# Windowed attention with sinks and routed low-rank feed-forward, both layer-normalised

A Trainium2 kernel in raw Bass for eight cores, and a series of changes to it. Each change is traced through the code, then its result is given.

Each of eight cores handles 1024 rows plus a 512-row halo, looping over 16 head pairs and, within a pair, two halves `n` of four steps `c`. A step issues the score matmuls into `psS`, adds the bias and takes a minimum on VectorE, exponentiates on ScalarE, transposes the probabilities on TensorE and later multiplies them by V. Projection matmuls are Python generators in `Feed`, which interleaves them with the steps by counting columns against a `debt`. Weights are cast to bf16 by DMAs on the GpSimd queue, and spent slots of weights, input and attention buffers are reused for the residual tiles `R1`, for the `WT` blocks and for all `WO` blocks but the first. `Plan.put` gives every marked instruction a semaphore token, and the `after` lists and the `own` wait are what order engines, DMAs and slot reuse.

## The inputs

The reference program's inputs, by name, type and shape, before any split over the cores:

~~~text
L0_attn_x: float32 [1, 8192, 2048]
L0_attn_Wq: float32 [2048, 2048]
L0_attn_Wk: float32 [2048, 2048]
L0_attn_Wv: float32 [2048, 2048]
L0_attn_Wo: float32 [2048, 2048]
L0_attn_dog_params: float32 [32, 7]
L0_attn_sinks: float32 [32]
L0_ffn_weight: float32 [2048, 2048]
L0_ffn_lora_A: float32 [8, 16, 2048]
L0_ffn_lora_B: float32 [8, 2048, 16]
L0_ffn_router_w: float32 [8, 2048]
~~~

## The kernel

This version passes the check below.

~~~python
import numpy as np
import contextlib
import collections
import concourse.bass as bass
import concourse.mybir as mybir
from concourse.bass_utils import run_bass_kernel_spmd
F32 = mybir.dt.float32
BF16 = mybir.dt.bfloat16
ALU = mybir.AluOpType
ACT = mybir.ActivationFunctionType
NCORES = 8
DM = 2048
TOWN = 1024
TALL = 1536
NPAIR = 16
NI = 16
BIG = 1.0e30
HUGE = 3.0e38
EPS = 1e-5
SCALE = 64 ** -0.5
SQ2 = float(np.sqrt(2.0))
GW = 768
ENGINE_SEM = {"T": "sT", "V": "sV", "S": "sS", "G": "sG"}
DMA_RING = {"Y": [f"dY{i}" for i in range(12)], "G": [f"dG{i}" for i in range(8)]}
ALL_SEMS = list(ENGINE_SEM.values()) + DMA_RING["Y"] + DMA_RING["G"]
class Plan:
    def __init__(self):
        self.queue = {e: [] for e in "TVSGY"}
        self.value = {s: 0 for s in ALL_SEMS}
        self.waited = {e: {} for e in "TVSGY"}
        self.turn = {"Y": 0, "G": 0}
    def put(self, eng, fn, after=(), mark=False, dma=False, own=None):
        after = [t for t in after if t is not None]
        signal = None
        if dma:
            ring = DMA_RING[eng]
            sem = ring[self.turn[eng] % len(ring)]
            self.turn[eng] += 1
            if self.value[sem]:
                after.append((sem, self.value[sem]))
            self.value[sem] += 16
            signal = (sem, 16)
        elif mark:
            sem = ENGINE_SEM[eng]
            self.value[sem] += 1
            signal = (sem, 1)
        waits = [own] if own else []
        for s, v in after:
            if eng == "T" and s == "sT":
                continue
            if self.waited[eng].get(s, 0) < v:
                self.waited[eng][s] = v
                waits.append((s, v))
        self.queue[eng].append((fn, waits, signal))
        return (signal[0], self.value[signal[0]]) if signal else None
    def emit(self, block, sems):
        def runner(items):
            def run(eng):
                for fn, waits, signal in items:
                    for s, v in waits:
                        eng.wait_ge(sems[s], v)
                    ins = fn(eng)
                    if signal is not None:
                        ins.then_inc(sems[signal[0]], signal[1])
            return run
        block.tensor(runner(self.queue["T"]))
        block.vector(runner(self.queue["V"]))
        block.scalar(runner(self.queue["S"]))
        block.gpsimd(runner(self.queue["G"]))
        block.sync(runner(self.queue["Y"]))
class Feed:
    def __init__(self):
        self.work = collections.deque()
        self.debt = 0.0
    def add(self, name, gen):
        self.work.append((name, gen))
    def one(self):
        try:
            self.debt -= next(self.work[0][1])
        except StopIteration:
            self.work.popleft()
    def run(self, cols):
        self.debt += cols
        while self.work and self.debt > 0:
            self.one()
        if not self.work:
            self.debt = 0.0
    def until(self, names):
        while any(name in names for name, _ in self.work):
            self.one()
    def drain(self):
        while self.work:
            self.one()
        self.debt = 0.0
def build_program(nc):
    x_in = nc.dram_tensor("xt", [3 * 128, NI * 512], F32, kind="ExternalInput")
    xr_in = nc.dram_tensor("xr", [TOWN, DM], F32, kind="ExternalInput")
    wq_in = nc.dram_tensor("wq", [NPAIR * 128, NI * 128], F32, kind="ExternalInput")
    wk_in = nc.dram_tensor("wk", [NPAIR * 128, NI * 128], F32, kind="ExternalInput")
    wv_in = nc.dram_tensor("wv", [8 * 128, NI * 256], F32, kind="ExternalInput")
    wo_in = nc.dram_tensor("wo", [4 * 128, NI * 512], F32, kind="ExternalInput")
    wt_in = nc.dram_tensor("wt", [4 * 128, NI * 512], F32, kind="ExternalInput")
    ar_in = nc.dram_tensor("ar", [128, NI * 136], F32, kind="ExternalInput")
    bt_in = nc.dram_tensor("bt", [128, DM], F32, kind="ExternalInput")
    dog_in = nc.dram_tensor("dog", [32, 8], F32, kind="ExternalInput")
    snk_in = nc.dram_tensor("snk", [128, 32], F32, kind="ExternalInput")
    cid_in = nc.dram_tensor("cid", [32, 4], F32, kind="ExternalInput")
    y_out = nc.dram_tensor("y", [TOWN, DM], F32, kind="ExternalOutput")
    g_dram = nc.dram_tensor("gscr", [2 * 32, GW], F32, kind="Internal")
    NB = 106400
    sb = nc.alloc_sbuf_tensor("sb", [128, NB], BF16)
    sf = sb.bitcast(F32)
    NF = NB // 2
    top = [0]
    def take(n):
        off = top[0]
        top[0] += (n + 15) // 16 * 16
        assert top[0] <= NB, top[0]
        return off
    XT = [take(8192) for _ in range(3)]
    AT = take(16384)
    WO0 = take(8192)
    LATE0 = top[0]
    WK, WQ = [0, 0], [0, 0]
    WK[0], WQ[0] = take(2048), take(2048)
    WK[1], WQ[1] = take(2048), take(2048)
    WV = [take(4096) for _ in range(2)]
    LATE1 = top[0]
    KT = [take(1536) for _ in range(2)]
    QT = [take(1024) for _ in range(2)]
    VS = [take(3072) for _ in range(2)]
    PB = [take(642) for _ in range(6)]
    PT = [[take(2560) for _ in range(2)] for _ in range(2)]
    BI = [[take(2 * 642) for _ in range(2)] for _ in range(2)]
    HB = [[take(2 * 512) for _ in range(2)] for _ in range(2)]
    SX = [take(2 * 642) for _ in range(4)]
    LATE2 = top[0]
    IDB = take(128)
    NSK = take(2 * 32)
    STA = [take(2 * 8) for _ in range(4)]
    LNS = [take(2 * 32) for _ in range(8)]
    DGP = SX[3]
    SETUP = PT[0][0]
    WO = [WO0] + XT
    R1 = [WV[0], WK[0], WV[1], WK[1]] + [LATE1 + 4096 * t for t in range(4)]
    WT = [LATE1 + 16384, WO0, XT[0], XT[1]]
    ART = LATE1 + 16384 + 8192
    BTT = ART + 2176
    YB = [BTT + 2048, BTT + 4096]
    SCX = [YB[1] + 2048 + 128 * k for k in range(4)]
    SCT = [SCX[3] + 128 + 128 * k for k in range(8)]
    RTS = [SCT[7] + 128 + 128 * k for k in range(2)]
    assert LATE0 + 16384 <= LATE1 and RTS[1] + 128 <= LATE2
    def b(off, *dims, row=0, rows=128):
        return bass.AP(sb, row * NB + off, [[NB, rows]] + [list(d) for d in dims])
    def f(off, *dims, row=0, rows=128):
        return bass.AP(sf, row * NF + off // 2, [[NF, rows]] + [list(d) for d in dims])
    ctx = contextlib.ExitStack()
    psP = [ctx.enter_context(nc.psum_tensor(f"psP{i}", [128, 512], F32)) for i in range(3)]
    psT = [ctx.enter_context(nc.psum_tensor(f"psT{i}", [128, 1024], BF16)) for i in range(2)]
    psS = ctx.enter_context(nc.psum_tensor("psS", [128, 1536], F32))
    HEAD = (0, 768)
    sems = {s: ctx.enter_context(nc.semaphore(s)) for s in ALL_SEMS}
    def p(t, off, *dims, row=0, rows=128):
        pitch = 1536 if t is psS else 1024 if t is psT[0] or t is psT[1] else 512
        return bass.AP(t, row * pitch + off, [[pitch, rows]] + [list(d) for d in dims])
    plan = Plan()
    put = plan.put
    def load_cast(dst, src, row0, cols, width, after=(), c0=0):
        return put("G", lambda g: g.dma_start(
            out=b(dst, [1, width]),
            in_=bass.AP(src, row0 * cols + c0, [[cols, 128], [1, width]])),
            after=after, dma=True)
    wk_tok, wq_tok, wv_tok = {}, {}, {}
    wk_done, wq_done, wv_done = {}, {}, {}
    x_tok = [[None] * 4 for _ in range(3)]
    def load_wk(pr):
        wk_tok[pr] = load_cast(WK[pr % 2], wk_in, pr * 128, NI * 128, 2048,
                               after=[wk_done.get(pr - 2)])
    def load_wq(pr):
        wq_tok[pr] = load_cast(WQ[pr % 2], wq_in, pr * 128, NI * 128, 2048,
                               after=[wq_done.get(pr - 2)])
    def load_wv(g):
        wv_tok[g] = load_cast(WV[g % 2], wv_in, g * 128, NI * 256, 4096,
                              after=[wv_done.get(g - 2)])
    def load_x(blk):
        for q in range(4):
            x_tok[blk][q] = load_cast(XT[blk] + q * 2048, x_in, blk * 128, NI * 512, 2048,
                                      c0=q * 2048)
    t_dog = put("Y", lambda y: y.dma_start(out=f(DGP, [1, 8], rows=32), in_=dog_in.ap()),
                dma=True)
    t_cid = put("Y", lambda y: y.dma_start(out=f(DGP + 16, [1, 4], rows=32), in_=cid_in.ap()),
                dma=True)
    t_snk = put("Y", lambda y: y.dma_start(out=f(NSK, [1, 32]), in_=snk_in.ap()), dma=True)
    load_wk(0)
    load_x(0)
    load_wv(0)
    load_x(1)
    load_wq(0)
    regs = {}
    def fill_zero(g):
        regs["zero"] = g.alloc_register("fillzero")
        return g.reg_mov(regs["zero"], 0.0)
    put("G", fill_zero)
    t_i0 = put("G", lambda g: g.memset(b(IDB, [1, 128]), 1.0), mark=True)
    t_id = put("G", lambda g: g.affine_select(
        b(IDB, [1, 128]), b(IDB, [1, 128]), [[-1, 128]], ALU.is_equal, regs["zero"],
        base=0, channel_multiplier=1), after=[t_i0], mark=True)
    DST, TA, TB, GG, GH = [SETUP + 2 * GW * k for k in range(5)]
    t_dst = put("G", lambda g: g.iota(f(DST, [1, GW], rows=32), [[-1, GW]], base=639,
                                      channel_multiplier=0,
                                      allow_small_or_imprecise_dtypes=True), mark=True)
    load_wk(1)
    load_x(2)
    load_wq(1)
    load_wv(1)
    def col(k, n=1, step=1):
        return f(DGP + 2 * k, [step, n], rows=32)
    def vop(fn, *after):
        return put("V", fn, after=after, mark=True)
    def sop(fn, *after):
        return put("S", fn, after=after, mark=True)
    t_neg = vop(lambda v: v.tensor_scalar_mul(f(NSK, [1, 32]), f(NSK, [1, 32]), -1.0), t_snk)
    z = col(1, 2, 3)
    mu = col(2, 2, 3)
    az, ez, dz, eq, lz, sp, ac, nb_, na1, ncc, flg = (
        col(12, 2), col(14, 2), col(16, 2), col(18, 2), col(20, 2), col(22, 2), col(24, 2),
        col(26, 2), col(28), col(29), col(30))
    t = vop(lambda v: v.tensor_scalar_mul(az, z, -1.0), t_dog)
    t = vop(lambda v: v.tensor_tensor(az, az, z, ALU.min), t)
    t = sop(lambda s: s.activation(ez, az, ACT.Exp), t)
    t = vop(lambda v: v.tensor_scalar_add(dz, ez, 1.0), t)
    tl = sop(lambda s: s.activation(lz, dz, ACT.Ln), t)
    t = vop(lambda v: v.tensor_scalar_add(dz, dz, -1.0), t, tl)
    t = vop(lambda v: v.tensor_single_scalar(eq, dz, 0.0, ALU.is_equal), t)
    t = vop(lambda v: v.tensor_tensor(dz, dz, eq, ALU.add), t)
    t = vop(lambda v: v.tensor_tensor(lz, lz, eq, ALU.add), t, tl)
    t = vop(lambda v: v.reciprocal(dz, dz), t)
    t = vop(lambda v: v.tensor_tensor(lz, lz, dz, ALU.mult), t)
    t = vop(lambda v: v.tensor_tensor(lz, lz, ez, ALU.mult), t)
    t = vop(lambda v: v.scalar_tensor_tensor(out=sp, in0=z, scalar=0.0, in1=lz,
                                             op0=ALU.max, op1=ALU.add), t)
    t = vop(lambda v: v.tensor_scalar_mul(sp, sp, SQ2), t)
    t = vop(lambda v: v.reciprocal(ac, sp), t)
    t_ab = vop(lambda v: v.scalar_tensor_tensor(out=nb_, in0=mu, scalar=-1.0, in1=ac,
                                                op0=ALU.mult, op1=ALU.mult), t)
    t_n1 = vop(lambda v: v.tensor_scalar_mul(na1, col(0), -1.0), t_dog)
    t_n2 = vop(lambda v: v.tensor_scalar_mul(ncc, col(6), -1.0), t_dog)
    t_fl = vop(lambda v: v.tensor_scalar(flg, col(8), 0.0, BIG, ALU.is_equal, ALU.mult), t_cid)
    def row(off, c0=0, n=GW):
        return f(off + 2 * c0, [1, n], rows=32)
    t1 = sop(lambda s: s.activation(row(TA), row(DST), ACT.Square, bias=col(26),
                                    scale=col(24)), t_dst, t_ab)
    t1 = sop(lambda s: s.activation(row(TA), row(TA), ACT.Exp, scale=-1.0), t1)
    t2 = sop(lambda s: s.activation(row(TB), row(DST), ACT.Square, bias=col(27),
                                    scale=col(25)), t_dst, t_ab)
    t2 = sop(lambda s: s.activation(row(TB), row(TB), ACT.Exp, scale=-1.0), t2)
    t = vop(lambda v: v.tensor_scalar(row(GG), row(TA), na1, ncc, ALU.mult, ALU.add),
            t1, t_n1, t_n2)
    t = vop(lambda v: v.scalar_tensor_tensor(out=row(GG), in0=row(TB), scalar=col(3),
                                             in1=row(GG), op0=ALU.mult, op1=ALU.add), t, t2)
    t = vop(lambda v: v.memset(row(GG, 0, 128), BIG), t)
    t = vop(lambda v: v.memset(row(GG, 640, GW - 640), BIG), t)
    t_gh = vop(lambda v: v.tensor_scalar(row(GH), row(GG), flg, None, ALU.add), t, t_fl)
    t_g = [put("Y", lambda y, k=k: y.dma_start(
        out=bass.AP(g_dram, k * 32 * GW, [[GW, 32], [1, GW]]), in_=row([GG, GH][k])),
        after=[t_gh], dma=True) for k in range(2)]
    t_pz = [vop(lambda v, k=k: v.memset(p(psS, HEAD[k] + 640, [1, 1]), 0.0)) for k in range(2)]
    bias_tok, halo_tok = {}, {}
    ttr_last, ttr_halo_last, sink_tok = {}, {}, {}
    def load_bias(pr):
        for hh in range(2):
            h = 2 * pr + hh
            sink_tok[pr, hh] = put("S", lambda s, h=h, pr=pr, hh=hh: s.activation(
                f(BI[pr % 2][hh] + 2 * 640, [1, 1]), f(NSK + 2 * h, [1, 1]), ACT.Copy),
                after=[t_neg, ttr_last.get(pr - 2)], mark=True)
            bias_tok[pr, hh] = put("Y", lambda y, h=h, pr=pr, hh=hh: y.dma_start(
                out=f(BI[pr % 2][hh], [1, 640]),
                in_=bass.AP(g_dram, h * GW, [[1, 128], [1, 640]])),
                after=[t_g[0], ttr_last.get(pr - 2)], dma=True)
            halo_tok[pr, hh] = put("Y", lambda y, h=h, pr=pr, hh=hh: y.dma_start(
                out=f(HB[pr % 2][hh], [1, 512]),
                in_=bass.AP(g_dram, (32 + h) * GW, [[1, 128], [1, 512]])),
                after=[t_g[1], ttr_halo_last.get(pr - 2)], dma=True)
    load_bias(0)
    banks = list(psP)
    bank_free = dict.fromkeys(range(3))
    bank_ready = collections.deque(range(3))
    def next_bank():
        k = bank_ready.popleft()
        return k, banks[k]
    def release(k, tok):
        bank_free[k] = tok
        bank_ready.append(k)
        return tok
    def bank_ap(bank, *dims, rows=128):
        tens, off = bank if isinstance(bank, tuple) else (bank, 0)
        return p(tens, off, *dims, rows=rows)
    k_tok, q_tok, v_tok = {}, {}, {}
    s_last, pv_last = {}, {}
    def k_group(pr, blk):
        k, bank = next_bank()
        for i in range(NI):
            tok = put("T", lambda t, i=i: t.matmul(
                bank_ap(bank, [1, 512]), b(WK[pr % 2] + i * 128, [1, 128]),
                b(XT[blk] + i * 512, [1, 512]), start=(i == 0), stop=(i == NI - 1)),
                after=[wk_tok[pr], x_tok[blk][i // 4], bank_free[k]], mark=(i == NI - 1))
            yield 512
        wk_done[pr] = tok
        k_tok[pr, blk] = release(k, put("S", lambda s: s.activation(
            b(KT[pr % 2] + blk * 512, [1, 512]), bank_ap(bank, [1, 512]), ACT.Copy),
            after=[tok, s_last.get(pr - 2)], mark=True))
    def q_group(pr, blk):
        k, bank = next_bank()
        for i in range(NI):
            tok = put("T", lambda t, i=i: t.matmul(
                bank_ap(bank, [1, 512]), b(WQ[pr % 2] + i * 128, [1, 128]),
                b(XT[blk + 1] + i * 512, [1, 512]), start=(i == 0), stop=(i == NI - 1)),
                after=[wq_tok[pr], x_tok[blk + 1][i // 4], bank_free[k]],
                mark=(i == NI - 1))
            yield 512
        wq_done[pr] = tok
        q_tok[pr, blk] = release(k, put("S", lambda s: s.activation(
            b(QT[pr % 2] + blk * 512 + 127, [128, 4], [-1, 128]),
            bank_ap(bank, [128, 4], [1, 128]), ACT.Copy,
            scale=-SCALE), after=[tok, s_last.get(pr - 2)], mark=True))
    def v_group(g, tile):
        k, bank = next_bank()
        blk, part = tile // 4, tile % 4
        for i in range(NI):
            tok = put("T", lambda t, i=i: t.matmul(
                bank_ap(bank, [1, 256]), b(XT[blk] + i * 512 + part * 128, [1, 128]),
                b(WV[g % 2] + i * 256, [1, 256]), start=(i == 0), stop=(i == NI - 1)),
                after=[wv_tok[g], x_tok[blk][i // 4], bank_free[k]], mark=(i == NI - 1))
            yield 256
        wv_done[g] = tok
        v_tok[g, tile] = release(k, put("S", lambda s: s.activation(
            b(VS[g % 2] + tile * 256, [1, 256]), bank_ap(bank, [1, 256]), ACT.Copy),
            after=[tok, pv_last.get(2 * g - 3)], mark=True))
    steps = [(pr, n, c) for pr in range(NPAIR) for n in range(2) for c in range(4)]
    s_tok, e_tok, norm_tok, tr_tok = {}, {}, {}, {}
    at_tok = {}
    def scores(u):
        pr, n, c = steps[u]
        tile = n * 4 + c
        shared = None
        for hh, c0, w in ((0, 0, 512), (1, 0, 256), (1, 256, 384), (0, 512, 128)):
            tok = put("T", lambda t, hh=hh, c0=c0, w=w: t.matmul(
                p(psS, HEAD[hh] + c0, [1, w]),
                b(QT[pr % 2] + tile * 128, [1, 128], row=64 * hh, rows=64),
                b(KT[pr % 2] + tile * 128 + c0, [1, w], row=64 * hh, rows=64),
                start=True, stop=True, tile_position=(64 * hh, 0)),
                after=[k_tok[pr, n], k_tok[pr, n + 1], q_tok[pr, n], t_pz[0], t_pz[1],
                       ttr_tok.get((u - 1, 0)), ttr_tok.get((u - 1, 1))],
                mark=(w < 300), own=shared if w == 128 else None)
            if w == 256:
                shared = tok
        s_tok[u] = tok
        s_last[pr] = tok
    def bias_min(u, hh):
        pr, n, c = steps[u]
        st = STA[u % 4]
        sx = SX[u % 2 * 2 + hh]
        halo = (4 - c) * 128 if n == 0 else 0
        first = None
        if halo:
            first = put("V", lambda v: v.tensor_tensor_reduce(
                out=f(sx, [1, halo]), in0=p(psS, HEAD[hh], [1, halo]),
                in1=f(HB[pr % 2][hh], [1, halo]), scale=1.0, scalar=HUGE,
                op0=ALU.add, op1=ALU.min, accum_out=f(st + 4 * hh, [1, 1])),
                after=[s_tok[u], halo_tok[pr, hh], e_tok.get((u - 2, hh))], mark=True)
            ttr_halo_last[pr] = first
        init = f(st + 4 * hh, [1, 1]) if halo else HUGE
        ttr_last[pr] = ttr_tok[u, hh] = put("V", lambda v: v.tensor_tensor_reduce(
            out=f(sx + 2 * halo, [1, 641 - halo]), in0=p(psS, HEAD[hh] + halo, [1, 641 - halo]),
            in1=f(BI[pr % 2][hh] + 2 * halo, [1, 641 - halo]), scale=1.0, scalar=init,
            op0=ALU.add, op1=ALU.min, accum_out=f(st + 4 * hh + 2, [1, 1])),
            after=[s_tok[u], bias_tok[pr, hh], sink_tok[pr, hh], first,
                   e_tok.get((u - 2, hh))], mark=True)
    ttr_tok = {}
    def exponent(u, hh):
        st = STA[u % 4]
        e_tok[u, hh] = put("S", lambda s: s.activation(
            b(PB[u % 3 * 2 + hh], [1, 641]), f(SX[u % 2 * 2 + hh], [1, 641]), ACT.Exp,
            bias=f(st + 4 * hh + 2, [1, 1]), scale=-1.0,
            accum_out=f(st + 8 + 2 * hh, [1, 1])),
            after=[ttr_tok[u, hh], tr_tok.get((u - 3, hh))], mark=True)
    def normalise(u):
        st = STA[u % 4]
        rec = put("V", lambda v: v.reciprocal(f(st + 12, [1, 2]), f(st + 8, [1, 2])),
                  after=[e_tok[u, 0], e_tok[u, 1]], mark=True)
        for hh in range(2):
            pb = PB[u % 3 * 2 + hh]
            norm_tok[u, hh] = put("V", lambda v, hh=hh, pb=pb: v.tensor_scalar_mul(
                b(pb, [1, 640]), b(pb, [1, 640]), f(st + 12 + 2 * hh, [1, 1])),
                after=[rec, e_tok[u, hh]], mark=True)
    def transpose(u, hh):
        for k in range(5):
            tr_tok[u, hh] = put("T", lambda t, k=k: t.transpose(
                p(psT[hh], k * 128, [1, 128]), b(PB[u % 3 * 2 + hh] + k * 128, [1, 128]),
                b(IDB, [1, 128])), after=[norm_tok[u, hh], psT_free[hh], t_id],
                mark=(k == 4))
    psT_free = [None, None]
    pt_tok = {}
    def unload(u, hh):
        pr, n, c = steps[u]
        dst = b(PT[n][hh] + c * 640, [1, 640])
        src = p(psT[hh], 0, [1, 640])
        after = [tr_tok[u, hh], pv_last.get((pr - 1, n))]
        if hh == 0:
            tok = put("V", lambda v: v.tensor_copy(dst, src), after=after, mark=True)
        else:
            tok = put("S", lambda s: s.activation(dst, src, ACT.Copy), after=after, mark=True)
        pt_tok[u, hh] = psT_free[hh] = tok
    def pv(pr, n):
        g = pr // 2
        u = pr * 8 + n * 4
        k, bank = next_bank()
        ready = [pt_tok[u + c, hh] for c in range(4) for hh in range(2)]
        for kb in (3, 4, 2, 5, 1, 6, 0, 7):
            c0, c1 = max(0, kb - 4), min(3, kb)
            for hh in range(2):
                tok = put("T", lambda t, hh=hh, kb=kb, c0=c0, c1=c1: t.matmul(
                    p(bank, c0 * 128, [1, (c1 - c0 + 1) * 128], row=64 * hh, rows=64),
                    b(VS[g % 2] + (n * 4 + kb) * 256 + ((2 * pr + hh) % 4) * 64, [1, 64]),
                    b(PT[n][hh] + c0 * 640 + (kb - c0) * 128, [512, c1 - c0 + 1], [1, 128]),
                    start=(kb == 3), stop=(kb == 7), tile_position=(0, 64 * hh)),
                    after=ready + [v_tok[g, n * 4 + kb], bank_free[k]], mark=(kb == 7))
        pv_last[pr, n] = tok
        if n == 1:
            pv_last[pr] = tok
        at_tok[pr, n] = release(k, put("V", lambda v: v.tensor_copy(
            b(AT + pr * 1024 + n * 512, [1, 512]), p(bank, 0, [1, 512])),
            after=[tok], mark=True))
    wo_tok, wt_tok = {}, {}
    wo_done = {}
    r_tok = {}
    ln_tok = {}
    stat_tok = {}
    def wo_mm(t, oc, i, k, bank, first, last):
        return put("T", lambda e: e.matmul(
            bank_ap(bank, [1, 512]), b(AT + i * 1024 + t * 128, [1, 128]),
            b(WO[oc] + i * 512, [1, 512]), start=first, stop=last),
            after=[wo_tok[oc], at_tok[i, t // 4], bank_free[k]], mark=last)
    def wo_group(t, oc, i0=0, i1=NI):
        k, bank = next_bank()
        for i in range(i0, i1):
            tok = wo_mm(t, oc, i, k, bank, i == i0, i == i1 - 1)
            yield 512
        wo_done[oc] = tok
        add_chunk(t, oc, k, bank, tok, 0, i1 == NI)
        if i1 == NI:
            left[t] -= 1
            if not left[t]:
                norm1(t)
    left = [4] * 8
    def add_chunk(t, oc, k, bank, tok, which, whole=True):
        rc = R1[t] + oc * 1024
        r = release(k, put("V", lambda v: v.tensor_tensor(
            f(rc, [1, 512]), bank_ap(bank, [1, 512]), f(rc, [1, 512]), ALU.add),
            after=[tok, r_tok[t]], mark=True))
        if not whole:
            r_tok[t] = r
            return
        stat_tok[t] = put("V", lambda v: v.bn_stats(
            f(LNS[t] + 12 * oc, [1, 6]), f(rc, [1, 512])), after=[r], mark=True)
    def ln_scales(t, which):
        ls = LNS[t]
        a = put("V", lambda v: v.bn_aggr(f(ls + 48, [1, 2]), f(ls, [1, 24])),
                after=[stat_tok[t]], mark=True)
        e = put("V", lambda v: v.tensor_scalar_add(f(ls + 52, [1, 1]), f(ls + 50, [1, 1]), EPS),
                after=[a], mark=True)
        l = put("S", lambda s: s.activation(f(ls + 54, [1, 1]), f(ls + 52, [1, 1]), ACT.Ln),
                after=[e], mark=True)
        return put("S", lambda s: s.activation(f(ls + 56, [1, 1]), f(ls + 54, [1, 1]), ACT.Exp,
                                               scale=-0.5), after=[l], mark=True)
    yb_tok, yb_free = {}, {0: None, 1: None}
    def norm1(t):
        ls = LNS[t]
        rs = ln_scales(t, 0)
        ln_tok[t] = r_tok[t] = put("V", lambda v: v.tensor_scalar(
            f(R1[t], [1, DM]), f(R1[t], [1, DM]), f(ls + 48, [1, 1]), f(ls + 56, [1, 1]),
            ALU.subtract, ALU.mult), after=[rs, stat_tok[t]], mark=True)
        if t in (4, 5):
            y_cast(t)
    def y_cast(t):
        yb_tok[t] = put("S", lambda s: s.activation(b(YB[t % 2], [1, DM]), f(R1[t], [1, DM]),
                                                    ACT.Copy),
                        after=[ln_tok[t], yb_free[t % 2], late_tok[0]], mark=True)
    yt_tok = {}
    def y_transpose(t, half):
        for k in range(8):
            tok = put("T", lambda e, k=k: e.transpose(
                p(psT[half], k * 128, [1, 128]), b(YB[t % 2] + (half * 8 + k) * 128, [1, 128]),
                b(IDB, [1, 128])), after=[yb_tok[t], psT_free[half], t_id], mark=(k == 7))
        yb_free[t % 2] = tok
        yt_tok[t] = psT_free[half] = put("S", lambda s: s.activation(
            b(AT + half * 8 * 1024 + t * 128, [1024, 8], [1, 128]),
            p(psT[half], 0, [128, 8], [1, 128]), ACT.Copy), after=[tok], mark=True)
        if half == 1 and t + 2 in ln_tok:
            y_cast(t + 2)
    scx_tok, scx_free = {}, dict.fromkeys(range(4))
    sct_tok = {}
    rt_tok = {}
    def router(t):
        k, bank = next_bank()
        for i in range(NI):
            tok = put("T", lambda e, i=i: e.matmul(
                bank_ap(bank, [1, 136]), b(AT + i * 1024 + t * 128, [1, 128]),
                b(ART + i * 136, [1, 136]), start=(i == 0), stop=(i == NI - 1)),
                after=[art_tok[0], yt_tok[t], bank_free[k]], mark=(i == NI - 1))
        rs = RTS[t % 2]
        tens, off = bank if isinstance(bank, tuple) else (bank, 0)
        lg, mx, rep, mr, ex, wd = (f(rs + 16 * j, [1, 8]) for j in range(6))
        nm, dn = f(rs + 96, [1, 1]), f(rs + 98, [1, 1])
        w1 = vop(lambda v: v.tensor_copy(lg, p(tens, off, [1, 8])), tok, scx_tok.get(t - 2))
        w2 = vop(lambda v: v.max(out=mx, in_=lg), w1)
        w3 = vop(lambda v: v.tensor_copy(f(rs + 32, [1, 2]), f(rs + 16, [1, 2])), w2, t_rep[t % 2])
        w4 = vop(lambda v: v.tensor_scalar_mul(nm, f(rs + 16, [1, 1]), -1.0), w2)
        w5 = vop(lambda v: v.match_replace(out=mr, in_to_replace=rep, in_values=lg,
                                           imm_value=-HUGE), w3)
        e1 = sop(lambda s: s.activation(ex, lg, ACT.Exp, bias=nm), w4)
        w6 = vop(lambda v: v.tensor_single_scalar(mr, mr, -HUGE, ALU.is_equal), w5)
        w7 = vop(lambda v: v.tensor_tensor_reduce(
            out=wd, in0=mr, in1=ex, scale=1.0, scalar=0.0, op0=ALU.mult, op1=ALU.add,
            accum_out=dn), w6, e1)
        w8 = vop(lambda v: v.reciprocal(dn, dn), w7)
        w9 = vop(lambda v: v.tensor_scalar(wd, wd, dn, 2.0, ALU.mult, ALU.mult), w8)
        scx_tok[t] = release(k, vop(lambda v: v.tensor_tensor(
            b(SCX[t % 4], [16, 8], [1, 16]), p(tens, off + 8, [16, 8], [1, 16]),
            f(rs + 80, [1, 8], [0, 16]), ALU.mult), w9, scx_free[t % 4]))
    def scx_transpose(t):
        tok = put("T", lambda e: e.transpose(
            p(psT[t % 2], 0, [1, 128]), b(SCX[t % 4], [1, 128]), b(IDB, [1, 128])),
            after=[scx_tok[t], psT_free[t % 2], t_id], mark=True)
        scx_free[t % 4] = tok
        sct_tok[t] = psT_free[t % 2] = put("S", lambda s: s.activation(
            b(SCT[t], [1, 128]), p(psT[t % 2], 0, [1, 128]), ACT.Copy), after=[tok], mark=True)
    def ffn_main(t, oc):
        k, bank = next_bank()
        for i in range(NI):
            put("T", lambda e, i=i: e.matmul(
                bank_ap(bank, [1, 512]), b(AT + i * 1024 + t * 128, [1, 128]),
                b(WT[oc] + i * 512, [1, 512]), start=(i == 0), stop=False),
                after=[wt_tok[oc], yt_tok[t], bank_free[k]])
        return k, bank
    def ffn_low(t, oc, k, bank):
        tok = put("T", lambda e: e.matmul(
            bank_ap(bank, [1, 512]), b(SCT[t], [1, 128]), b(BTT + oc * 512, [1, 512]),
            start=False, stop=True), after=[sct_tok[t], btt_tok[0]], mark=True)
        add_chunk(t, oc, k, bank, tok, 1)
        if oc == 3:
            norm2(t)
    out_tok = []
    def norm2(t):
        ls = LNS[t]
        rs = ln_scales(t, 1)
        for half in range(2):
            tok = put("V", lambda v, half=half: v.tensor_scalar(
                f(R1[t] + half * 2048, [1, 1024]), f(R1[t] + half * 2048, [1, 1024]),
                f(ls + 48, [1, 1]), f(ls + 56, [1, 1]), ALU.subtract, ALU.mult),
                after=[rs, stat_tok[t]], mark=True)
            out_tok.append(put("Y", lambda y, half=half: y.dma_start(
                out=bass.AP(y_out, t * 128 * DM + half * 1024, [[DM, 128], [1, 1024]]),
                in_=f(R1[t] + half * 2048, [1, 1024])), after=[tok], dma=True))
    feed = Feed()
    def k_or_q(kind, pr, blk):
        feed.add((kind, pr, blk), (k_group if kind == "k" else q_group)(pr, blk))
    def v_tiles(g, tiles):
        for tl in tiles:
            feed.add(("v", g, tl), v_group(g, tl))
    late_tok = [None]
    art_tok, btt_tok = [None], [None]
    t_rep = [None, None]
    def load_r(t, eng, after):
        r_tok[t] = put(eng, lambda e: e.dma_start(
            out=f(R1[t], [1, DM]),
            in_=bass.AP(xr_in, t * 128 * DM, [[DM, 128], [1, DM]])), after=after, dma=True)
    def load_wo(oc, after=()):
        wo_tok[oc] = load_cast(WO[oc], wo_in, oc * 128, NI * 512, 8192, after=after)
    k_or_q("k", 0, 0)
    v_tiles(0, range(4))
    k_or_q("k", 0, 1)
    k_or_q("q", 0, 0)
    feed.drain()
    def window_work(pr):
        if pr == 0:
            v_tiles(0, range(4, 8))
            k_or_q("k", 1, 0)
            k_or_q("k", 1, 1)
        k_or_q("k", pr, 2)
        k_or_q("q", pr, 1)
        if pr and pr % 2 == 0:
            v_tiles(pr // 2, range(6, 8))
        if pr + 1 < NPAIR:
            if pr:
                k_or_q("k", pr + 1, 0)
                k_or_q("k", pr + 1, 1)
            k_or_q("q", pr + 1, 0)
        if pr % 2 == 0:
            v_tiles(pr // 2, range(8, 12))
        elif pr // 2 + 1 < 8:
            v_tiles(pr // 2 + 1, range(6))
        if pr == 15:
            for t, oc in EARLY:
                feed.add(("w", t, oc), wo_group(t, oc, 0, NI - 1))
    EARLY = [(0, 0), (1, 0)]
    LATER = [(2, 0), (3, 0)]
    pending_pv = collections.deque()
    def pv_due(u):
        if pending_pv and u >= pending_pv[0][0]:
            _, pr, n = pending_pv.popleft()
            feed.until([("v", pr // 2, tl) for tl in range(4 * n, 4 * n + 8)])
            pv(pr, n)
            if pr == 15 and n == 0:
                for (t, oc), (t2, oc2) in zip(LATER, EARLY):
                    feed.add(("w", t, oc), wo_group(t, oc))
                    feed.add(("w", t2, oc2), wo_group(t2, oc2, NI - 1, NI))
                for oc in (1, 2, 3):
                    for t in range(4):
                        feed.add(("w", t, oc), wo_group(t, oc))
    U = len(steps) - 1
    for u, (pr, n, c) in enumerate(steps):
        if n == 0 and c == 0:
            feed.until([("k", pr, 0), ("k", pr, 1), ("q", pr, 0)])
            window_work(pr)
            quota = (73728 if pr == 0 else 65536) / 8
        if n == 1 and c == 0:
            feed.until([("k", pr, 2), ("q", pr, 1)])
            if pr + 2 < NPAIR:
                load_wk(pr + 2)
                load_wq(pr + 2)
            if pr == 14:
                load_r(1, "G", [wk_done[14], wq_done[14]])
            if pr == 15:
                load_r(3, "G", [wk_done[15], wq_done[15]])
                load_wo(3, [wk_done[15], wq_done[15], wv_done[7]])
        scores(u)
        bias_min(u, 0)
        bias_min(u, 1)
        feed.run(quota * 0.25)
        exponent(u, 0)
        if u > 1:
            transpose(u - 2, 0)
            transpose(u - 2, 1)
            unload(u - 2, 0)
        feed.run(quota * 0.25)
        if u > 1:
            unload(u - 2, 1)
        exponent(u, 1)
        if u:
            normalise(u - 1)
        if c == 3:
            pending_pv.append((u + 3, pr, n))
        pv_due(u)
        feed.run(quota * 0.5)
        if n == 0 and c == 0 and pr + 1 < NPAIR:
            load_bias(pr + 1)
        if n == 0 and c == 2 and pr % 2 == 1:
            if pr // 2 + 2 < 8:
                load_wv(pr // 2 + 2)
            if pr == 13:
                load_r(0, "G", [wv_done[6]])
            if pr == 15:
                load_r(2, "G", [wv_done[7]])
        if n == 1 and c == 3:
            if pr == 2:
                load_wo(0)
            if pr == 14:
                feed.until([("k", 15, 0), ("k", 15, 1), ("q", 15, 0)])
                load_wo(1, [wk_done[15], wv_done[7]])
                load_wo(2, [wq_done[15], wv_done[7]])
    normalise(U)
    for u in (U - 1, U):
        for hh in range(2):
            transpose(u, hh)
            unload(u, hh)
        feed.run(4096 if u < U else 8192)
    pv_due(U + 3)
    late = [pv_last[15], at_tok[15, 1], e_tok[U, 0], e_tok[U, 1]]
    for t in range(4, 8):
        load_r(t, "Y", late)
    wt_tok[0] = load_cast(WT[0], wt_in, 0, NI * 512, 8192, after=late)
    art_tok[0] = load_cast(ART, ar_in, 0, NI * 136, NI * 136, after=late)
    btt_tok[0] = load_cast(BTT, bt_in, 0, DM, DM, after=late)
    late_tok[0] = at_tok[15, 1]
    for k in range(2):
        t_rep[k] = vop(lambda v, k=k: v.memset(f(RTS[k] + 32, [1, 8]), HUGE), *late)
    for i in range(3):
        banks.append((psS, 512 * i))
        release(3 + i, ttr_tok[U, 1])
    feed.drain()
    y_cast(0)
    y_cast(1)
    idx = 0
    for oc in range(4):
        for t in range(4, 8):
            for w in wo_group(t, oc):
                pass
            idx += 1
            if 3 <= idx < 11:
                y_transpose((idx - 3) // 2, (idx - 3) % 2)
        if oc < 3:
            wt_tok[oc + 1] = load_cast(WT[oc + 1], wt_in, (oc + 1) * 128, NI * 512, 8192,
                                       after=[wo_done[oc]])
    for t in range(4):
        router(t)
    held = []
    for t in range(4):
        held.append((t, 0) + ffn_main(t, 0))
    for t in range(4):
        scx_transpose(t)
    for h in held:
        ffn_low(*h)
    idx = 0
    for oc in range(1, 4):
        for t in range(4):
            ffn_low(t, oc, *ffn_main(t, oc))
            idx += 1
            if idx <= 8:
                y_transpose(4 + (idx - 1) // 2, (idx - 1) % 2)
            if idx in (8, 9, 10, 11):
                router(4 + idx - 8)
            if idx in (11, 12):
                scx_transpose(4 + idx - 11)
    for t in range(4, 8):
        for oc in range(4):
            ffn_low(t, oc, *ffn_main(t, oc))
            if t == 4 and oc < 2:
                scx_transpose(6 + oc)
    def finish_all(y):
        ins = None
        for s in DMA_RING["Y"]:
            if plan.value[s]:
                ins = y.wait_ge(sems[s], plan.value[s])
        return ins
    put("Y", finish_all, after=out_tok)
    with nc.Block() as block:
        plan.emit(block, sems)
    ctx.close()
    return nc
def kernel(L0_attn_x, L0_attn_Wq, L0_attn_Wk, L0_attn_Wv, L0_attn_Wo,
           L0_attn_dog_params, L0_attn_sinks, L0_ffn_weight, L0_ffn_lora_A,
           L0_ffn_lora_B, L0_ffn_router_w):
    f32 = np.float32
    x = np.asarray(L0_attn_x, dtype=f32).reshape(8192, DM)
    def cols(w, width):
        w = np.asarray(w, dtype=f32)
        n = w.shape[1] // width
        return np.ascontiguousarray(
            w.reshape(NI, 128, n, width).transpose(2, 1, 0, 3).reshape(n * 128, NI * width))
    wq = cols(L0_attn_Wq, 128)
    wk = cols(L0_attn_Wk, 128)
    wv = cols(L0_attn_Wv, 256)
    wo = cols(L0_attn_Wo, 512)
    wt = cols(np.asarray(L0_ffn_weight, dtype=f32).T, 512)
    at = np.asarray(L0_ffn_lora_A, dtype=f32).reshape(128, DM).T
    rw = np.asarray(L0_ffn_router_w, dtype=f32).T
    ar = cols(np.concatenate([rw, at], axis=1), 136)
    bt = np.ascontiguousarray(
        np.transpose(np.asarray(L0_ffn_lora_B, dtype=f32), (0, 2, 1)).reshape(128, DM))
    dog = np.zeros((32, 8), f32)
    dog[:, :7] = np.asarray(L0_attn_dog_params, dtype=f32)
    snk = np.ascontiguousarray(np.broadcast_to(
        np.asarray(L0_attn_sinks, dtype=f32).reshape(1, 32), (128, 32)))
    nc = bass.Bass("TRN2", target_bir_lowering=False)
    build_program(nc)
    mybir.codegen_inst_isa_subclasses(nc)
    def flip(a):
        return np.ascontiguousarray(a.reshape(-1, 128, DM)[:, ::-1]).reshape(-1, DM)
    in_maps = []
    for c in range(NCORES):
        own = x[c * TOWN:(c + 1) * TOWN]
        halo = x[c * TOWN - 512:c * TOWN] if c else np.zeros((512, DM), f32)
        xs = np.concatenate([halo, own], axis=0)
        xt = xs.reshape(3, 512, NI, 128).transpose(0, 3, 2, 1).reshape(3 * 128, NI * 512)
        in_maps.append({
            "xt": np.ascontiguousarray(xt), "xr": flip(own),
            "wq": wq, "wk": wk, "wv": wv, "wo": wo, "wt": wt, "ar": ar, "bt": bt,
            "dog": dog, "snk": snk, "cid": np.full((32, 4), float(c), f32),
        })
    res = run_bass_kernel_spmd(nc, in_maps, core_ids=list(range(NCORES)))
    y = np.concatenate([flip(r["y"]) for r in res.results], axis=0)
    return y.reshape(1, 8192, DM)
~~~

## The check

Each version is built for the chip and then run in the instruction-level simulator with its race detector on. The run must end, and the outputs must be finite and agree with the reference within bounds. A version can fail by a data race (a PSUM bank conflict among them), a semaphore race, a deadlock, NaN or inf, wrong values, a read of memory that it has not written, or a refusal by the build. The simulator fills memory that was never written with NaN and refuses most reads of bytes that still belong to an earlier tile.

## Change 1, to the kernel above

~~~diff
--- before.py
+++ after.py
@@ -604,8 +604,8 @@
         if pr == 15:
             for t, oc in EARLY:
                 feed.add(("w", t, oc), wo_group(t, oc, 0, NI - 1))
-    EARLY = [(0, 0), (1, 0)]
-    LATER = [(2, 0), (3, 0)]
+    EARLY = [(0, 0), (1, 0), (2, 0), (0, 1)]
+    LATER = [(3, 0), (1, 1), (2, 1), (3, 1)]
     pending_pv = collections.deque()
     def pv_due(u):
         if pending_pv and u >= pending_pv[0][0]:
@@ -616,7 +616,7 @@
                 for (t, oc), (t2, oc2) in zip(LATER, EARLY):
                     feed.add(("w", t, oc), wo_group(t, oc))
                     feed.add(("w", t2, oc2), wo_group(t2, oc2, NI - 1, NI))
-                for oc in (1, 2, 3):
+                for oc in (2, 3):
                     for t in range(4):
                         feed.add(("w", t, oc), wo_group(t, oc))
     U = len(steps) - 1
~~~

The change moves two more output-projection groups, (2, 0) and (0, 1), into `EARLY` and lets `LATER` take the rest of column blocks 0 and 1. Two things are to be checked: whether `r_tok[2]` is set by `load_r` before `wo_group` for (2, 0) reaches `add_chunk`, and whether `EARLY`, `LATER` and the shortened loop still finish each (t, oc) exactly once, as `left` counts.

`load_r(2, "G", [wv_done[7]])` stands at `n == 0 and c == 2` of pair 15, behind that step's last `feed.run`, when 3 × 8192 = 24576 columns have been granted. The feed holds 16384 columns of K and Q, then 15 × 512 = 7680 for each `EARLY` group, so (2, 0) ends at column 39424, which is reached in the fifth step. `r_tok[2]` exists by then and `add_chunk` waits on it. Group (0, 1) needs `wo_tok[1]`, set at the end of pair 14. Of `at_tok`, the partial `EARLY` groups need the entries `[0..14, 0]`, all set before pair 15.

`left[t]` falls only when `i1 == NI`. The four `EARLY` groups each get one finishing call through `zip`, `LATER` adds (3, 0), (1, 1), (2, 1) and (3, 1), and the loop adds `oc` 2 and 3 for four `t`. That makes sixteen distinct completions, four per `t`. Tile 0 has two partial groups; its finishers are queued behind both, where `r_tok[0]` is the later VectorE add. Every sum is complete when `norm1` runs.

Verdict: it passes the check.

Result: the version passed the check.

## Change 2, on top of change 1

~~~diff
--- before.py
+++ after.py
@@ -656,19 +656,17 @@
         feed.run(quota * 0.5)
         if n == 0 and c == 0 and pr + 1 < NPAIR:
             load_bias(pr + 1)
-        if n == 0 and c == 2 and pr % 2 == 1:
-            if pr // 2 + 2 < 8:
+        if n == 1 and c == 3:
+            if pr % 2 == 0 and pr // 2 + 2 < 8:
                 load_wv(pr // 2 + 2)
-            if pr == 13:
-                load_r(0, "G", [wv_done[6]])
-            if pr == 15:
-                load_r(2, "G", [wv_done[7]])
-        if n == 1 and c == 3:
             if pr == 2:
                 load_wo(0)
+            if pr == 12:
+                load_r(0, "G", [wv_done[6]])
             if pr == 14:
                 feed.until([("k", 15, 0), ("k", 15, 1), ("q", 15, 0)])
                 load_wo(1, [wk_done[15], wv_done[7]])
+                load_r(2, "G", [wv_done[7]])
                 load_wo(2, [wq_done[15], wv_done[7]])
     normalise(U)
     for u in (U - 1, U):
~~~

The change issues `load_wv` and the `load_r` calls for tiles 0 and 2 earlier, at the last step of an even pair. Two things are to be checked: whether `wv_done`, as it stands at that step, names the last `v_group` matmul that reads the `WV` slot being overwritten, and whether each `WV` load still completes before the first `v_group` that uses it.

`v_group` executes `wv_done[g] = tok` behind its loop, so the assignment runs only when the generator is resumed past its sixteenth `yield 256`. `Feed.run` stops once `self.debt > 0` is false. Pair 0 queues 73728 columns, tile 11 of group 0 last, and grants 73728 / 8 in each of eight steps; `until` also charges the debt. After the last `feed.run` at `n == 1 and c == 3` the debt is exactly 0. Tile 11's sixteen matmuls are queued, but its generator is suspended at the final yield and `wv_done[0]` still holds tile 10's token. `load_wv(2)` overwrites `WV[0]` behind that token, so nothing orders the write against tile 11's reads.

`wv_tok[2]` is set in pair 0, `v_tiles(2, ...)` starts in pair 3, and every matmul there waits on it, so that side holds. The moved `load_r(0)` and `load_r(2)` take equally stale tokens for `R1[0]` and `R1[2]`, but pair 0 comes first: a race on `WV[0]`.

Verdict: it fails with a data race.

Result: the version failed with a data race.

~~~text
RaceCondition: Single-core race (core 0)
WRITE(sb) without proper synchronization with prior op READ(sb) which is PE instruction #413, but this WRITE is only synchronized with PE instructions through #412. The current op is SDMA packets on SWDGE queue 0 (qPoolDynamic) engines 0,1,2,3,4,5,6,7,8,9,10,11,12,13,14,15 (#20 on engine 0).
Prior Instruction I-529 :  PE Matmult out=[dt.float32@psP1_set:[[512, 128], [1, 256]]] in=[dt.bfloat16@sb_set+57344:[[106400, 128], [1, 256]], dt.bfloat16@sb_set+16768:[[106400, 128], [1, 128]]] start_tensor_calc=True stop_tensor_calc=False tile_size=(128, 128) tile_position=(0, 0) 
[cut]
~~~

## Change 3, on top of change 1

~~~diff
--- before.py
+++ after.py
@@ -29,7 +29,7 @@
         self.value = {s: 0 for s in ALL_SEMS}
         self.waited = {e: {} for e in "TVSGY"}
         self.turn = {"Y": 0, "G": 0}
-    def put(self, eng, fn, after=(), mark=False, dma=False, own=None):
+    def put(self, eng, fn, after=(), mark=False, dma=False):
         after = [t for t in after if t is not None]
         signal = None
         if dma:
@@ -44,7 +44,7 @@
             sem = ENGINE_SEM[eng]
             self.value[sem] += 1
             signal = (sem, 1)
-        waits = [own] if own else []
+        waits = []
         for s, v in after:
             if eng == "T" and s == "sT":
                 continue
@@ -343,18 +343,15 @@
     def scores(u):
         pr, n, c = steps[u]
         tile = n * 4 + c
-        shared = None
-        for hh, c0, w in ((0, 0, 512), (1, 0, 256), (1, 256, 384), (0, 512, 128)):
+        for hh, c0, w, last in ((0, 0, 512, False), (1, 0, 256, False),
+                                (1, 256, 384, False), (0, 512, 128, True)):
             tok = put("T", lambda t, hh=hh, c0=c0, w=w: t.matmul(
                 p(psS, HEAD[hh] + c0, [1, w]),
                 b(QT[pr % 2] + tile * 128, [1, 128], row=64 * hh, rows=64),
                 b(KT[pr % 2] + tile * 128 + c0, [1, w], row=64 * hh, rows=64),
                 start=True, stop=True, tile_position=(64 * hh, 0)),
                 after=[k_tok[pr, n], k_tok[pr, n + 1], q_tok[pr, n], t_pz[0], t_pz[1],
-                       ttr_tok.get((u - 1, 0)), ttr_tok.get((u - 1, 1))],
-                mark=(w < 300), own=shared if w == 128 else None)
-            if w == 256:
-                shared = tok
+                       ttr_tok.get((u - 1, 0)), ttr_tok.get((u - 1, 1))], mark=last)
         s_tok[u] = tok
         s_last[pr] = tok
     def bias_min(u, hh):
@@ -656,19 +653,17 @@
         feed.run(quota * 0.5)
         if n == 0 and c == 0 and pr + 1 < NPAIR:
             load_bias(pr + 1)
-        if n == 0 and c == 2 and pr % 2 == 1:
-            if pr // 2 + 2 < 8:
+        if n == 1 and c == 3:
+            if pr % 2 == 0 and pr // 2 + 2 < 8:
                 load_wv(pr // 2 + 2)
-            if pr == 13:
-                load_r(0, "G", [wv_done[6]])
-            if pr == 15:
-                load_r(2, "G", [wv_done[7]])
-        if n == 1 and c == 3:
             if pr == 2:
                 load_wo(0)
+            if pr == 12:
+                load_r(0, "G", [wv_done[6]])
             if pr == 14:
                 feed.until([("k", 15, 0), ("k", 15, 1), ("q", 15, 0)])
                 load_wo(1, [wk_done[15], wv_done[7]])
+                load_r(2, "G", [wv_done[7]])
                 load_wo(2, [wq_done[15], wv_done[7]])
     normalise(U)
     for u in (U - 1, U):
~~~

The change drops the `own` wait and the extra mark in `scores`, and issues `load_wv` and two `load_r` calls earlier. Two things are to be checked: whether the two heads' matmuls that share a bank of `psS` stay apart without that wait, and whether `wv_done` at the new points covers every `v_group` matmul reading the `WV` slot to be overwritten.

`HEAD = (0, 768)` and a bank holds 512 fp32 columns. `(1, 0, 256, False)` writes columns 768 to 1023 of `psS` and `(0, 512, 128, True)` writes 512 to 639: one bank. Their `tile_position` values, `(64, 0)` and `(0, 0)`, are different row tiles. The Trainium skill's PSUM page states that different row tiles cannot access one bank at the same time and that software must synchronise them. Here `mark=last` marks only the fourth matmul, `put` skips every `sT` wait on queue `T`, and `own` is gone. The tokens left in `after` name ScalarE and VectorE work, so nothing orders the two writes and they can meet in the bank.

`wv_done[g]` is assigned only when a `v_group` generator is resumed past its last yield. At the end of pair 0 the debt is exactly 0 and tile 11 is suspended there, so `load_wv(2)` waits for the matmuls through tile 10 and not for those of tile 11. That is a second fault, but it is queued at `u` = 7, while the bank conflict stands already in `scores(0)`.

Verdict: it fails with a data race.

Result: the version failed with a data race.

~~~text
PsumBankConflict: PSUM bank conflict (core 0): PE WRITE(psS) and the earlier PE WRITE(psS) both use PSUM bank 6, partitions 0-31, and nothing orders them: the earlier instruction is PE instruction #114 and engine PE is only synchronized with PE instructions through #112. PSUM collision: two Tensor Engine matmuls from different row tiles (stationary operands at SBUF partitions 64 and 0, tiling mode 64x128) write the same PSUM bank quadrant (partitions 0-127 and 0-127) without ordering. The PE array runs different row tiles of one tiling mode concurrently; on trn2 this is NRT error 1004 (PSUM_COLLISION) at 4 or more fp32 columns per matmul and silently wrong sums at 1-2 columns. Order the two with a semaphore wait, or put them on different banks. (neuron-cc's scheduler fences such pairs, in a pass concourse does not run; Tile serializes the accesses to each PSUM bank.)
[cut]
~~~
